# Gather rebalancing in a GNN message kernel: a second column-copied tile every sixteenth pair, a new DMA/ACT/DVE split of the first, and a reordered tail

A Trainium2 kernel in raw Bass, reviewed for correctness before it was run.

## The reference

~~~python
import numpy as np
import jax
import jax.numpy as jnp
def _softmax(x, axis=-1):
    return jax.nn.softmax(x, axis=axis)
def _gelu(x):
    return jax.nn.gelu(x, approximate=True)
def _silu(x):
    return jax.nn.silu(x)
def _sigmoid(x):
    return jax.nn.sigmoid(x)
def _layernorm(x, axis=-1, eps=1e-05):
    m = jnp.mean(x, axis=axis, keepdims=True)
    v = jnp.var(x, axis=axis, keepdims=True)
    return (x - m) / jnp.sqrt(v + eps)
def _scatter_add(tgt, idx, src, axis=0):
    return tgt.at[idx].add(src)
def _segment_sum(src, seg, n):
    return jax.ops.segment_sum(src, seg, n)
kernel_name = 'mk_gnn_resnorm_d1_gnn_r8_6c7342'
def setup_inputs(seed: int=0):
    np.random.seed(seed)
    _w = jnp.asarray
    def _rec_inputs():
        import jax
        import jax.numpy as jnp
        _gk = jax.random.key(seed)
        x = -0.0005121 + 1.001 * jax.random.normal(jax.random.fold_in(_gk, 1), (12500, 64), jnp.float32)
        _s = jax.random.randint(jax.random.fold_in(_gk, 2), (100000,), 0, 12500, jnp.int32)
        _d = jax.random.randint(jax.random.fold_in(_gk, 3), (100000,), 0, 12500, jnp.int32)
        _loop = jnp.arange(12500, dtype=jnp.int32)
        src = jnp.concatenate([_s, _d, _loop])
        dst = jnp.concatenate([_d, _s, _loop])
        _o = jnp.argsort(dst, stable=True)
        src = src[_o]
        dst = dst[_o]
        edge_attr_32 = 0.000216709 + 1.00012 * jax.random.normal(jax.random.fold_in(_gk, 12), (212500, 32), jnp.float32)
        return (x, src, dst, edge_attr_32)
    x, src, dst, edge_attr_32 = _rec_inputs()
    def _L0_gnn_setup():
        import jax, jax.numpy as jnp
        import numpy as np
        N_NODES = 6250
        N_EDGES = 100000
        D_NODE = 64
        D_EDGE = 32
        D_HID = 128
        def _mlp(x, W1, b1, W2, b2):
            return jax.nn.relu(x @ W1 + b1) @ W2 + b2
        key = jax.random.key(seed)
        ks = jax.random.split(key, 12)
        inp = {'nodes': jax.random.normal(ks[0], (N_NODES, D_NODE), dtype=jnp.float32), 'row': jax.random.randint(ks[1], (N_EDGES,), 0, N_NODES, dtype=jnp.int32), 'col': jax.random.randint(ks[2], (N_EDGES,), 0, N_NODES, dtype=jnp.int32), 'edge_features': jax.random.normal(ks[3], (N_EDGES, D_EDGE), dtype=jnp.float32)}
        d_in_msg = 2 * D_NODE + D_EDGE
        inp['mW1'] = jax.random.normal(ks[4], (d_in_msg, D_HID), dtype=jnp.float32) / np.sqrt(d_in_msg)
        inp['mb1'] = jnp.zeros((D_HID,), dtype=jnp.float32)
        inp['mW2'] = jax.random.normal(ks[5], (D_HID, D_NODE), dtype=jnp.float32) / np.sqrt(D_HID)
        inp['mb2'] = jnp.zeros((D_NODE,), dtype=jnp.float32)
        d_in_upd = 2 * D_NODE
        inp['uW1'] = jax.random.normal(ks[6], (d_in_upd, D_HID), dtype=jnp.float32) / np.sqrt(d_in_upd)
        inp['ub1'] = jnp.zeros((D_HID,), dtype=jnp.float32)
        inp['uW2'] = jax.random.normal(ks[7], (D_HID, D_NODE), dtype=jnp.float32) / np.sqrt(D_HID)
        inp['ub2'] = jnp.zeros((D_NODE,), dtype=jnp.float32)
        return inp
    _L0_gnn_all = _L0_gnn_setup()
    _L0_gnn_in = {k: v for k, v in _L0_gnn_all.items() if k in ('mW1', 'mb1', 'mW2', 'mb2', 'uW1', 'ub1', 'uW2', 'ub2')}
    del _L0_gnn_all
    return {'x': x, 'src': src, 'dst': dst, 'edge_attr_32': edge_attr_32, 'L0_gnn_mW1': _L0_gnn_in['mW1'], 'L0_gnn_mb1': _L0_gnn_in['mb1'], 'L0_gnn_mW2': _L0_gnn_in['mW2'], 'L0_gnn_mb2': _L0_gnn_in['mb2'], 'L0_gnn_uW1': _L0_gnn_in['uW1'], 'L0_gnn_ub1': _L0_gnn_in['ub1'], 'L0_gnn_uW2': _L0_gnn_in['uW2'], 'L0_gnn_ub2': _L0_gnn_in['ub2']}
def reference(x, src, dst, edge_attr_32, L0_gnn_mW1, L0_gnn_mb1, L0_gnn_mW2, L0_gnn_mb2, L0_gnn_uW1, L0_gnn_ub1, L0_gnn_uW2, L0_gnn_ub2):
    import jax
    import jax.numpy as jnp
    def _L0_gnn_ref(nodes, row, col, edge_features, mW1, mb1, mW2, mb2, uW1, ub1, uW2, ub2):
        import jax, jax.numpy as jnp
        import numpy as np
        N_NODES = 6250
        N_EDGES = 100000
        D_NODE = 64
        D_EDGE = 32
        D_HID = 128
        def _mlp(x, W1, b1, W2, b2):
            return jax.nn.relu(x @ W1 + b1) @ W2 + b2
        msg_in = jnp.concatenate([nodes[row], nodes[col], edge_features], axis=-1)
        messages = _mlp(msg_in, mW1, mb1, mW2, mb2)
        aggregated = jax.ops.segment_sum(messages, col, num_segments=nodes.shape[0])
        upd_in = jnp.concatenate([nodes, aggregated], axis=-1)
        return _mlp(upd_in, uW1, ub1, uW2, ub2)
    x = _layernorm(x + _L0_gnn_ref(x, src, dst, edge_attr_32, L0_gnn_mW1, L0_gnn_mb1, L0_gnn_mW2, L0_gnn_mb2, L0_gnn_uW1, L0_gnn_ub1, L0_gnn_uW2, L0_gnn_ub2), axis=-1)
    return x
_drawn_inputs = setup_inputs
def setup_inputs(seed=0):
    import zlib
    import numpy as np
    out = dict(_drawn_inputs(seed))
    spreads = {'L0_gnn_mb1': (0.0, 0.1),
     'L0_gnn_mb2': (0.0, 0.1),
     'L0_gnn_ub1': (0.0, 0.437),
     'L0_gnn_ub2': (0.0, 0.358)}
    factors = {}
    for name, (base, spread) in spreads.items():
        noise = np.random.default_rng([zlib.crc32(name.encode()), seed]).standard_normal(out[name].shape)
        drawn = base * np.exp(spread * noise) if base else spread * noise
        out[name] = jnp.asarray(drawn.astype(out[name].dtype))
    for name, factor in factors.items():
        out[name] = (out[name] * factor).astype(out[name].dtype)
    return out
~~~

## The kernel before

This version passed the check below.

Parts that the change does not touch are left out, as marked.

~~~python
from contextlib import ExitStack
from itertools import count as count_up
import concourse.bass as bass
from concourse import mybir
F32 = mybir.dt.float32
I32 = mybir.dt.int32
U8 = mybir.dt.uint8
ALU = mybir.AluOpType
ACT = mybir.ActivationFunctionType
AX_X = mybir.AxisListType.X
P = 128
N, E = 12500, 212500
D, DE, H = 64, 32, 128
EPS = 1e-5
TILES = 4
GE = TILES * P
PT = 2 * TILES
PW = PT * P
NG = -(-E // GE)
PAIRS = -(-E // PW)
SLOTS = 4
ITERS = PAIRS // SLOTS
LAST_PAIR = PAIRS - 1
LAST_COUNT = E - LAST_PAIR * PW
TAIL = LAST_COUNT - GE
ET = -(-E // P)
WIN = P - DE
WMAX = N - WIN
NC = 256
NP = NC // 2
CHUNKS = N // NC
LAST = (N - CHUNKS * NC) // 2
LAG = 6
ENDS = CHUNKS + 1 - (ITERS - LAG)
NEAR_END = PAIRS - 3
XC = PT * P
XN = N // XC
XLAST = (N - XN * XC) // 4
XL = 2
TABLE = [(q, P if q < XN else XLAST) for q in range(XN + 1)]
RAW = 6
FIRST = RAW + 1
PREP = 3
DFIRST = 6 * SLOTS
SI, SR = LAST_PAIR // 3, 3
ZEROS_ACT = (1, 3)
ZEROS_DVE = (0, 2, 4, 5, 6)
Q_FITS = 7
Q_WEIGHTS = 8
Q_DST = 4
Q_PAIRS = 8
X_AFTER = {0: 3, 1: 4, 3: 5, 5: 6}
CLEAR = 4096
ONES = 100
UPD, Y, SQUARES, SCALE, STORE, PUT = 0, 1, 2, 3, 4, 5
STAGES = ((UPD,), (Y,), (SQUARES,), (SCALE, PUT))
EARLY = 16
COL_FROM = 13
COL_TILE = PT - 1
COL_ROWS = 8
COL_ACT = 64
COL_LOAD = 16
COL_DVE = 24
COL_GROUP = 6
DVE_FROM = COL_ROWS + COL_ACT
WORD = 4
COL_MADE = 6
TAB = (PAIRS + 2) // 2
LAST_ROWS = TILES - 1
LAST_TILES = ((LAST_ROWS, P), (TILES, TAIL))
GR = H + 1
SUM_ROWS = -(-(N + P) // P) * P
assert RAW + SLOTS < COL_FROM <= EARLY and COL_MADE + 4 < COL_FROM < SLOTS * LAG
assert SLOTS < RAW < 2 * SLOTS and sorted(ZEROS_ACT + ZEROS_DVE) == list(range(-(-(XN + 1) // XL)))
assert PAIRS == SLOTS * ITERS == SI * SR + 1 and 0 < TAIL < P and LAST <= NP == P and len(STAGES) == SLOTS
assert N == 2 * (CHUNKS * NP + LAST) and N == 4 * (XN * 2 * P + XLAST) and ENDS == 3
def gnn_kernel(nc, x, xT, srcT, dst, dstT, edgeT, mW1, mb1, mW2T, mb2, uW1, ub1, uW2, ub2, out):
    table_src = nc.dram_tensor("table_src", (N, H), F32, kind="Internal").ap()
    table_dst = nc.dram_tensor("table_dst", (N, H), F32, kind="Internal").ap()
    sums_d = nc.dram_tensor("sums_d", (SUM_ROWS, GR), F32, kind="Internal").ap()
    with ExitStack() as ctx:
        def sb(name, shape, dt=F32):
            return ctx.enter_context(nc.sbuf_tensor(name, shape, dt))
        def pb(name, shape):
            return ctx.enter_context(nc.psum_tensor(name, shape, F32))
        def sem(name):
            return ctx.enter_context(nc.semaphore(name))
# ... lines 88 to 95 left out
        gath = sb("gath", [P, SLOTS, PW])
        onehot = sb("onehot", [P, SLOTS, PT * WIN])
        lhs = sb("lhs", [P, SLOTS, PW])
        rhs = sb("rhs", [P, SLOTS, H])
        xwin = sb("xwin", [D + 1, SLOTS, WIN])
        hid = sb("hid", [P, SLOTS, PW])
        deg = sb("deg", [P, SLOTS])
        place = sb("place", [P, PAIRS])
        lane = sb("lane", [P, 1])
        col_f = sb("col_f", [P, 2 * TAB])
        col_tab = sb("col_tab", [P, 2, P], I32)
        col_x = sb("col_x", [D, SLOTS, P])
        root = sb("root", [P, 1])
        ident = sb("ident", [P, P])
        iota = sb("iota", [P, WIN])
        ones = sb("ones", [P, P])
        w_src = sb("w_src", [P, H])
        w_dst = sb("w_dst", [D + 1, H])
        mw2t = sb("mw2t", [D, H])
        mb2c = sb("mb2c", [D, D + 1])
        uw1b = sb("uw1b", [D, H])
        w_agg = sb("w_agg", [H, H])
        w_x = sb("w_x", [D + 1, H])
        ub1c = sb("ub1c", [H, 1])
        uw2 = sb("uw2", [H, D])
# ... lines 121 to 191 left out
        raw_got = [sem(f"raw_got{i}") for i in range(RAW)]
        raw_zero = sem("raw_zero")
        raw_turned = sem("raw_turned")
        raw_copied = sem("raw_copied")
        raw_pre = sem("raw_pre")
        dst_b_in = [sem(f"dst_b_in{i}") for i in range(SLOTS)]
        edge_in = [sem(f"edge_in{i}") for i in range(SLOTS)]
        win_in = [sem(f"win_in{i}") for i in range(SLOTS)]
        first_wins = sem("first_wins")
        pe_steps = sem("pe_steps")
        rhs_made = sem("rhs_made")
        cols_listed = sem("cols_listed")
        cols_turned = sem("cols_turned")
        cols_tabled = sem("cols_tabled")
        cols_act = sem("cols_act")
        cols_dve = sem("cols_dve")
        col_zero = sem("col_zero")
        gath_zero = sem("gath_zero")
        rows_in = [sem(f"rows_in{i}") for i in range(SLOTS)]
        gathered = [sem(f"gathered{i}") for i in range(SLOTS)]
        last_made = sem("last_made")
        onehot_made = sem("onehot_made")
        lhs_made = sem("lhs_made")
        hsum_made = sem("hsum_made")
        hid_made = sem("hid_made")
# ... lines 217 to 254 left out
        def cols(start, count):
            return slice(start, start + count) if isinstance(start, int) else bass.ds(start, count)
        def pair(it, k, back=0):
            it, k = it + (k - back) // SLOTS, (k - back) % SLOTS
            p = it * SLOTS + k
            return None if isinstance(p, int) and not 0 <= p < PAIRS else (p, it, k)
        def is_last(p):
            return isinstance(p, int) and p == LAST_PAIR
        def hot(k, j, m):
# ... lines 264 to 269 left out
        def tiles_of(p):
            return [(first + j, m) for first, t, m in parts(p) for j in range(t)]
        def rows_of(p):
            return LAST_ROWS if is_last(p) else PT
        def count_of(p):
# ... lines 275 to 281 left out
        def pairs(eng, step, node, tail):
            for it in range(ITERS - 1):
                for k in range(SLOTS):
                    step(it, k)
                    if it >= LAG:
                        for stage in STAGES[k]:
                            node(it - LAG, stage, NP)
            def end(i, stage):
                c = ITERS - LAG + i
                node(c, stage, NP if c < CHUNKS else LAST, i)
            for k in range(SLOTS):
                step(ITERS - 1, k)
                for stage in STAGES[k]:
                    node(ITERS - 1 - LAG, stage, NP)
            tail(0)
            tail(1)
            tail(2)
            end(0, UPD)
            end(1, UPD)
            tail(3)
            end(2, UPD)
            end(0, Y)
            end(1, Y)
            end(2, Y)
            end(0, SQUARES)
            end(0, SCALE)
            end(1, SQUARES)
            end(0, PUT)
            end(1, SCALE)
            end(2, SQUARES)
            end(1, PUT)
            end(2, SCALE)
            end(2, PUT)
        def is_raw(p):
            return isinstance(p, int) and p < RAW
        def raw(r, j):
            return hid[:, r, j * D:(j + 1) * D] if r < SLOTS else raw_x[:, r - SLOTS, j, :]
        def has_cols(p):
            return COL_FROM <= p < PAIRS
        def col_tile(p):
            return LAST_ROWS if is_last(p) else COL_TILE
        def gathers_of(p):
            return rows_of(p) if is_last(p) else PT - has_cols(p)
        def got(p):
            return 16 * sum(gathers_of(q) for q in range(RAW, p + 1) if q % SLOTS == p % SLOTS)
        def col_batches(p):
            return sum(has_cols(q) for q in range(COL_FROM, p + 1))
        def col_before(p):
            return next((q for q in range(p - SLOTS, COL_FROM - 1, -SLOTS) if has_cols(q)), None)
        def has_rows(p):
            return COL_FROM <= p < LAST_PAIR
        def rows_got(p):
            return 16 * COL_ROWS * sum(has_rows(q) for q in range(p % SLOTS, p + 1, SLOTS))
        col_regs = count_up()
        def load_regs(eng, p, start, count):
            row, half = p % TAB, p // TAB
            regs = [eng.alloc_register(f"col{next(col_regs)}") for n in range(count)]
            for n in range(0, count, 32):
                eng.load(regs[n:n + 32], col_tab[row:row + 1, half, start + n:start + min(n + 32, count)])
            return regs
        def column(eng, reg, scaled):
            if not scaled:
                return xdeg[0:D, bass.ds(eng.snap(reg, donate=True, min_val=0, max_val=N - 1), 1)]
            at = eng.snap(reg, donate=True, min_val=0, max_val=(N - 1) * WORD, out_of_modulus=WORD)
            return xdeg[0:D, :].bitcast(U8)[:, bass.ds(at, WORD)].bitcast(F32)
        def copy_batch(eng, copy, k, start, regs):
            for n in range(0, len(regs), COL_GROUP):
                of = [column(eng, reg, start + n + j >= COL_ROWS) for j, reg in enumerate(regs[n:n + COL_GROUP])]
# ... lines 350 to 362 left out
        HALVES = (slice(0, DFIRST * PT), slice(DFIRST * PT, NG * TILES))
# ... lines 364 to 391 left out
        def store_rows(eng, phase, q, m):
# ... lines 393 to 396 left out
            else:
                to = (table_src, table_dst)[phase][q * XC:q * XC + 4 * m, :].rearrange("(p j) h -> p (j h)", j=4)
                of = rows[phase][0:m, q % SLOTS, 0:4 * H]
            eng.dma_start(to, of).then_inc(rows_stored[phase][q % SLOTS], 16)
        @block.sync
        def _(sp):
# ... lines 403 to 405 left out
            def load_pair(p, it, k):
                count = count_of(p)
                after(sp, pe_steps, steps_for_pre(p - SLOTS))
                sp.dma_start(lhs[WIN:P, k, 0:count], edgeT[:, cols(p * PW, count)]).then_inc(edge_in[k], 16)
                here = dst[cols(p * PW, count)].rearrange("(a n) -> a n", a=1)
                sp.dma_start(dst_t[0:WIN, k, 0:count], here.broadcast_to([WIN, count])).then_inc(dst_b_in[k], 16)
# ... lines 412 to 461 left out
            def load_rows(p, k):
# ... lines 463 to 465 left out
                if not has_rows(p - SLOTS):
                    sp.wait_ge(gath_zero, p - COL_FROM + 1)
                let(sp)
                for n, reg in enumerate(load_regs(sp, p, 0, COL_ROWS)):
# ... lines 470 to 512 left out
        def _(pool):
            def then(n, ins):
                ins.then_inc(consts, 1)
                pool.wait_ge(consts, n)
            then(1, nc.gpsimd.memset(ones[:, :], 1.0))
# ... lines 518 to 531 left out
            for r in range(RAW):
                for j in range(PT):
                    pool.indirect_dma_start(raw(r, j), None, x, src_by_tile(r, j, P)).then_inc(raw_got[r], 16)
            pool.wait_ge(fits_ready, 1)
            fit = pool.value_load(fits[0:1, 0:1], min_val=0, max_val=1)
            stored(pool, 0)
            def step(it, k):
# ... lines 539 to 546 left out
                for j, m in tiles_of(p)[0:gathers_of(p)]:
                    pool.indirect_dma_start(gath[0:m, k, j * H:(j + 1) * H], None, table_src, src_by_tile(p, j, m)).then_inc(gathered[k], 16)
            with pool.If(fit == 1):
                pool.wait_ge(idx_rest_in, 16)
                pairs(pool, step, lambda *chunk: None, lambda i: None)
            with pool.Else():
# ... lines 553 to 564 left out
                def tile(t, m):
# ... lines 566 to 569 left out
                    for got, table, ix, done in ((g_src, table_src, g_isrc, g_src_got), (g_dst, table_dst, g_idst, g_dst_got),
                                                 (g_old, sums_d, g_idst, g_old_got)):
                        pool.indirect_dma_start(got[0:m, :], None, table,
                                                bass.IndirectOffsetOnAxis(ap=ix[0:m, :], axis=0)).then_inc(done, 16)
                    pool.wait_ge(g_done, t + 1)
                    let(pool)
                    pool.indirect_dma_start(sums_d, bass.IndirectOffsetOnAxis(ap=g_iout[0:m, :], axis=0),
                                            g_new[0:m, :], None).then_inc(g_put, 16)
                tiles(pool, tile)
        @block.tensor
        def _(pe):
# ... lines 581 to 604 left out
            for q, m in TABLE:
# ... lines 606 to 615 left out
                if q == Q_WEIGHTS:
                    pe.wait_ge(node_w_in, 16 * 7)
                    nc.tensor.matmul(ps_node[:, 0:H], mw2t[:, :], uw1b[:, :], start=True, stop=True)
                    nc.tensor.matmul(ps_node[0:D + 1, H:2 * H], mb2c[:, :], uw1b[:, :], start=True, stop=True).then_inc(node_w, 1)
            pe.wait_ge(fits_ready, 1)
            fit = pe.value_load(fits[0:1, 0:1], min_val=0, max_val=1)
            def pre(p, it, k):
# ... lines 623 to 625 left out
                pe.wait_ge(rhs_made, p + 1)
                if is_raw(p):
                    pe.wait_ge(raw_copied, p + 1)
                    pe.wait_ge(raw_zero, 1)
                    for j in range(PT):
                        nc.tensor.matmul(to[:, j * H:(j + 1) * H], lhs[:, k, j * P:(j + 1) * P], rhs[:, k, :], start=True, stop=False)
                        mm = nc.tensor.matmul(to[:, j * H:(j + 1) * H], raw_t[:, j * P:(j + 1) * P], w_src[:, :], start=False, stop=True)
                    mm.then_inc(raw_pre, 1)
                    return
                pe.wait_ge(hsum_made, p - 1)
                for j, m in tiles_of(p):
                    by_cols = has_cols(p) and (j == col_tile(p) or j == TILES and is_last(p))
                    mm = nc.tensor.matmul(to[0:m, j * H:(j + 1) * H], lhs[:, k, j * P:j * P + m], rhs[:, k, :], start=True,
                                          stop=not by_cols)
                    if by_cols:
                        if p == COL_FROM:
                            pe.wait_ge(col_zero, 1)
                        if j == col_tile(p):
                            pe.wait_ge(cols_act, col_batches(p) + is_last(p))
                            pe.wait_ge(cols_dve, 2 * col_batches(p))
                        of = col_x[:, k if j == col_tile(p) else PAIRS % SLOTS, 0:m]
                        mm = nc.tensor.matmul(to[0:m, j * H:(j + 1) * H], of, w_src[0:D, :], start=False, stop=True)
                return mm
            def summing(p, it, k):
                bank = ps_sum[k % 2]
                pe.wait_ge(hid_made, p + 1)
                if is_last(p):
                    pe.wait_ge(last_made, len(LAST_TILES))
                pe.wait_ge(onehot_made, p + 1)
                after(pe, added, 2 * (p - 1))
                pe.wait_ge(rhs_made, min(p + SLOTS, PAIRS) if isinstance(p, int) else p + SLOTS)
                for j, m in tiles_of(p):
                    nc.tensor.matmul(bank[:, 0:WIN], hid[0:m, k, j * H:(j + 1) * H], hot(k, j, m),
                                     start=(j == 0), stop=(m == TAIL or j == PT - 1))
                return nc.tensor.matmul(bank[:, P:P + WIN], deg[0:WIN, k:k + 1].broadcast_to([WIN, P]), ident[0:WIN, 0:WIN],
                                        start=True, stop=True)
            def step(it, k):
                before = pair(it, k, 1)
                if it * SLOTS + k == COL_MADE + 1:
                    pe.wait_ge(cols_listed, 2)
                    for half in range(2):
                        ins = nc.tensor.transpose(ps_node[0:TAB, half * P:(half + 1) * P], col_f[:, half * TAB:(half + 1) * TAB], ident[:, :])
                    ins.then_inc(cols_turned, 1)
                if before and is_raw(before[0]):
                    turn_raw(before[0])
                if pair(it, k, 2):
                    done = summing(*pair(it, k, 2))
                if before and is_raw(before[0]):
                    pre(*before)
                if pair(it, k, -1) and not is_raw(pair(it, k, -1)[0]):
                    done = pre(*pair(it, k, -1))
                if pair(it, k, -PREP):
                    done = window(*pair(it, k, -PREP))
                done.then_inc(pe_steps, 1)
            def tail(i):
                if i in (0, 2):
                    summing(*pair(ITERS, 0, 2 - i // 2)).then_inc(pe_steps, 1)
            def node(c, k, m, i=0, general=False):
                bank = ps_ends[i]
                if k == UPD:
                    if general:
                        pe.wait_ge(g_copied, 2 * (N // P + 1))
                    else:
                        done = {CHUNKS - 1: NEAR_END, CHUNKS: PAIRS}[c] if isinstance(c, int) and c >= CHUNKS - 1 else (c + (LAG - 1)) * SLOTS
                        pe.wait_ge(added, 2 * done)
                        if i:
                            pe.wait_ge(hsum_made, PAIRS - 1)
# ... lines 693 to 696 left out
                    nc.tensor.matmul(bank[:, 0:2 * m], w_agg[:, :], agg[:, at], start=True, stop=False)
                    nc.tensor.matmul(bank[:, 0:2 * m], w_x[:, :], xdeg[0:D + 1, at], start=False, stop=True).then_inc(upd_pre, 1)
                if k == Y:
                    if c == 0:
# ... lines 701 to 709 left out
            with pe.If(fit == 1):
# ... lines 711 to 713 left out
                mm.then_inc(first_wins, 1)
                pe.wait_ge(rows_out[0], len(TABLE))
                pairs(pe, step, node, tail)
            with pe.Else():
                pe.wait_ge(rows_out[0], len(TABLE))
                pe.wait_ge(w_dst_in, 32)
                for q, m in TABLE:
                    make_rows(1, q, m)
                def tile(t, m):
                    pe.wait_ge(g_e_in, t * 16 + 16)
                    pe.wait_ge(g_col, t + 1)
                    nc.tensor.matmul(ps_pre[0][0:m, 0:H], g_e[:, 0:m], g_w, start=True, stop=True)
                    nc.tensor.transpose(ps_turn[0][0:m, 0:m], g_col_b[0:m, 0:m], ident[0:m, 0:m]).then_inc(g_mm, 1)
                    pe.wait_ge(g_ready, t + 1)
                    nc.tensor.matmul(ps_sum[0][0:m, 0:GR], g_same[0:m, 0:m], g_h[0:m, :], start=True, stop=True).then_inc(g_comb, 1)
                tiles(pe, tile)
                def part(b, m):
                    pe.wait_ge(g_back, b * 16 + 16)
                    after(pe, g_copied, 2 * b)
                    nc.tensor.transpose(ps_turn[0][:, 0:m], g_old[0:m, 0:H], ident[0:m, 0:m])
                    nc.tensor.transpose(ps_turn[1][0:D + 1, 0:m], g_old[0:m, GR - D - 1:GR], ident[0:m, 0:m]).then_inc(g_turn, 1)
                blocks(pe, part)
                all_nodes(pe, lambda c, k, m: node(c, k, m, 0, True), looped=False)
        @block.scalar
        def _(act):
            act.dma_start(w_src[0:D, :], mW1[0:D, :]).then_inc(weights_in, 16)
            act.wait_ge(consts, 7)
            nc.scalar.activation(root[:, :], eps[:, :], ACT.Sqrt)
            def zeros(i):
                to = xdeg[D:P, i * XL * XC:min((i + 1) * XL * XC, N)]
                nc.scalar.activation(to, ones[D:P, 0:1].broadcast_to([P - D, to.shape[1]]), ACT.Copy, scale=0.0).then_inc(xdeg_zero_act, 1)
            edge_w = mW1[2 * D:, :].rearrange("p (a h) -> p a h", a=1).broadcast_to([DE, SLOTS, H])
            small = [(rhs[WIN:P, :, :], edge_w, edge_w_in)] + [(to, a, node_w_in) for to, a in (
# ... lines 747 to 750 left out
            for to, of, done in small:
                act.dma_start(to, of).then_inc(done, 16)
            for i in ZEROS_ACT:
                zeros(i)
            def copy_raw(p):
                act.wait_ge(raw_turned, p + 1)
                after(act, raw_pre, p)
                nc.scalar.copy(raw_t[0:D, :], ps_pre[p % 2][0:D, :]).then_inc(raw_copied, 1)
            def copy_window(p, it, k):
                act.wait_ge(first_wins, 1) if isinstance(p, int) and p < PREP else act.wait_ge(pe_steps, steps_for_window(p))
                after(act, added, 2 * (p - SLOTS))
                nc.scalar.copy(rhs[0:WIN, k, :], win(p, k)).then_inc(rhs_made, 1)
            def copy_rows(q, m):
                act.wait_ge(rows_made, q + 1)
                after(act, rows_stored[0][q % SLOTS], q // SLOTS * 16)
                width = XC if m == P else 4 * H
                nc.scalar.copy(rows[0][0:m, q % SLOTS, 0:width], ps_pre[q % 2][0:m, 0:width]).then_inc(rows_out[0], 1)
            for q, m in TABLE:
                copy_rows(q, m)
                if q in X_AFTER:
                    load_x(act, X_AFTER[q])
                if q == Q_WEIGHTS:
                    act.wait_ge(node_w, 1)
                    nc.scalar.copy(w_agg[:, :], ps_node[:, 0:H]).then_inc(node_w_out, 1)
                    nc.scalar.copy(w_x[D:D + 1, :], ps_node[D:D + 1, H:2 * H]).then_inc(node_w_out, 1)
            act.wait_ge(fits_ready, 1)
            fit = act.value_load(fits[0:1, 0:1], min_val=0, max_val=1)
# ... lines 778 to 781 left out
            def relu_raw(p):
                after(act, pe_steps, steps_for_sum(p - SLOTS))
                act.wait_ge(raw_pre, p + 1)
                nc.scalar.activation(hid[:, p % SLOTS, :], ps_pre[p % 2][:, :], ACT.Relu).then_inc(hid_made, 1)
                act.wait_ge(hid_made, p + 1)
                act.sem_inc(hsum_made, 1)
# ... lines 788 to 791 left out
            def relu_last(p, it, k):
                act.wait_ge(pe_steps, steps_for_pre(p))
                for j, m in LAST_TILES:
                    at = slice(j * H, (j + 1) * H)
                    nc.scalar.activation(hid[0:m, k, at], ps_pre[k % 2][0:m, at], ACT.Relu).then_inc(last_made, 1)
            def step(it, k):
                before = pair(it, k, 1)
# ... lines 799 to 801 left out
                elif before:
                    relu(*before)
                p = it * SLOTS + k
                to = (k + 2) % SLOTS
                if has_cols(p + 2):
                    if p + 2 == COL_FROM:
                        first_regs(p + 2)
                    held = act_regs.pop() + load_regs(act, p + 2, COL_ROWS + COL_LOAD, COL_LOAD)
                    copy_batch(act, nc.scalar.copy, to, COL_ROWS, held)
                    for start in range(COL_ROWS + 2 * COL_LOAD, DVE_FROM, COL_LOAD):
                        done = copy_batch(act, nc.scalar.copy, to, start, load_regs(act, p + 2, start, COL_LOAD))
                    done.then_inc(cols_act, 1)
                if p + 2 >= COL_FROM and has_cols(p + 3):
                    first_regs(p + 3)
                if p + 2 == LAST_PAIR:
                    act.wait_ge(pe_steps, steps_for_pre(PAIRS - SLOTS))
                    let(act)
                    held = load_regs(act, PAIRS, 0, TAIL)
                    copy_batch(act, nc.scalar.copy, PAIRS % SLOTS, 0, held).then_inc(cols_act, 1)
                if pair(it, k, 1 - PREP) and pair(it, k, 1 - PREP)[0] >= PREP:
                    copy_window(*pair(it, k, 1 - PREP))
            def tail(i):
                if i == 0:
                    relu_last(*pair(ITERS, 0, 1))
                if i == 1:
# ... lines 827 to 849 left out
            with act.Else():
                for q, m in TABLE:
                    store_rows(act, 1, q, m)
                def part(b, m):
                    act.wait_ge(g_turn, b + 1)
                    at = cols(b * P, m)
                    nc.scalar.copy(agg[:, at], ps_turn[0][:, 0:m]).then_inc(g_copied, 1)
                    nc.scalar.copy(xdeg[D:D + 1, at], ps_turn[1][D:D + 1, 0:m]).then_inc(g_copied, 1)
                act.wait_ge(cleared, 2)
                blocks(act, part)
                all_nodes(act, node)
        @block.vector
        def _(dve):
            steps = [0]
            def link(ins):
                steps[0] += 1
                ins.then_inc(chain, 1)
                dve.wait_ge(chain, steps[0])
            def zeros(i):
                nc.vector.memset(xdeg[D:P, i * XL * XC:min((i + 1) * XL * XC, N)], 0.0).then_inc(xdeg_zero_dve, 1)
            nc.vector.memset(cent[D:D + 2, :], 0.0).then_inc(cent_zero, 1)
            for i in ZEROS_DVE[0:2]:
                zeros(i)
                if i == 0:
                    nc.vector.memset(w_src[D:P, :], 0.0).then_inc(xdeg_zero_dve, 1)
            nc.vector.memset(raw_t[D:P, :], 0.0).then_inc(raw_zero, 1)
            nc.vector.memset(col_x[:, :, 0:COL_ROWS], 0.0).then_inc(col_zero, 1)
            zeros(ZEROS_DVE[2])
            nc.vector.memset(agg[:, 0:CLEAR], 0.0).then_inc(cleared, 1)
# ... lines 879 to 885 left out
            for lo, hi, ba in sets:
                link(nc.vector.tensor_scalar(lo, lo, float(WMAX), None, ALU.min))
                link(nc.vector.tensor_tensor(hi, hi, lo, ALU.subtract))
                link(nc.vector.tensor_scalar(hi, hi, float(WIN - 1), 0.0, ALU.subtract, ALU.max))
                nc.vector.tensor_reduce(ba, hi, AX_X, ALU.add).then_inc(bad_made, 1)
            low_by_row = low[:, :].rearrange("p (a r) -> p a r", a=1).broadcast_to([SI, SI, SR])
            diagonal = ident[0:SI, 0:SI].rearrange("p (i a) -> p i a", a=1).broadcast_to([SI, SI, SR])
# ... lines 893 to 899 left out
            link(nc.vector.tensor_tensor(latest[:, :], latest[:, :], ps_sum[0][0:1, PAIRS:PAIRS + 1], ALU.add))
            nc.vector.tensor_scalar(fits[:, :], latest[:, :], 0.0, None, ALU.is_equal).then_inc(fits_ready, 1)
            nc.vector.tensor_copy(start_i[:, :], ps_sum[0][0:1, 0:PAIRS])
            link(nc.vector.tensor_copy(start_b[:, :], ps_sum[0][:, 0:PAIRS]))
# ... lines 904 to 918 left out
            def onehots(p, it, k):
                after(dve, pe_steps, steps_for_sum(p - SLOTS))
                for first, t, m in parts(p):
# ... lines 922 to 924 left out
                    ins = nc.vector.tensor_tensor(to, nums.broadcast_to([m, t, WIN]), at.broadcast_to([m, t, WIN]), ALU.is_equal)
                ins.then_inc(onehot_made, 1)
            def turned(p, it, k):
                count = count_of(p)
# ... lines 929 to 931 left out
                nc.vector.tensor_scalar(whole, whole.bitcast(I32), place[0:WIN, cols(p, 1)], 0.0, ALU.is_equal,
                                        ALU.add, accum_out=deg[0:WIN, k:k + 1]).then_inc(lhs_made, 1)
            for p in range(2):
                turned(p, 0, p)
                onehots(p, 0, p)
            nc.vector.memset(agg[:, CLEAR:N], 0.0).then_inc(cleared, 1)
            dve.wait_ge(fits_ready, 1)
            fit = dve.value_load(fits[0:1, 0:1], min_val=0, max_val=1)
            def add_gathered(p, it, k):
                if isinstance(p, int) and p == RAW:
                    dve.wait_ge(hsum_made, RAW)
                dve.wait_ge(pe_steps, steps_for_pre(p))
                dve.wait_ge(gathered[k], got(p))
                if has_rows(p):
                    dve.wait_ge(rows_in[k], rows_got(p))
                if is_last(p):
                    dve.wait_ge(last_made, len(LAST_TILES))
                at = slice(0, rows_of(p) * H)
                nc.vector.tensor_tensor(hid[:, k, at], ps_pre[k % 2][:, at], gath[:, k, at], ALU.add).then_inc(hsum_made, 1)
                if COL_FROM <= p + SLOTS < COL_FROM + SLOTS:
                    dve.wait_ge(hsum_made, p + 1)
                    nc.vector.memset(gath[:, k, COL_TILE * H:PW], 0.0).then_inc(gath_zero, 1)
            starts = {}
            def load_starts(p):
                regs = [dve.alloc_register(f"start{p + i}") for i in range(SLOTS)]
                dve.load(regs, start_i[0:1, p:p + SLOTS])
                starts.update((p + i, reg) for i, reg in enumerate(regs))
            def place_sums(p):
                at = bass.ds(dve.snap(starts.pop(p), donate=True, min_val=0, max_val=WMAX), WIN)
                dve.lower_ap(agg[:, at])
                dve.lower_ap(xdeg[D:D + 1, at])
                return at
            def add_sums(p, it, k, at=None):
                if at is None:
                    at = place_sums(p)
                dve.wait_ge(pe_steps, steps_for_sum(p))
                after(dve, added, 2 * p)
                nc.vector.tensor_tensor(agg[:, at], agg[:, at], ps_sum[k % 2][:, 0:WIN], ALU.add).then_inc(added, 1)
                nc.vector.tensor_tensor(xdeg[D:D + 1, at], xdeg[D:D + 1, at], ps_sum[k % 2][D:D + 1, P:P + WIN],
                                        ALU.add).then_inc(added, 1)
            def step(it, k):
                if isinstance(it, int) and (it, k) == (1, 0):
                    relative(1)
                before = pair(it, k, 1)
                if before and not is_raw(before[0]):
                    add_gathered(*before)
                if not (isinstance(it, int) and pair(it, k)[0] < 2):
                    onehots(*pair(it, k))
                p = it * SLOTS + k
                if p % SLOTS == SLOTS - 1:
                    load_starts(p - SLOTS + 1)
                at = place_sums(p - 3) if p >= 3 else None
                if p == COL_MADE:
                    dve.wait_ge(idx_last_in, 16)
                    for at_f, at_i in ((slice(0, LAST_PAIR), slice(COL_TILE, LAST_PAIR * PT, PT)),
                                       (slice(LAST_PAIR, 2 * TAB), slice(LAST_PAIR * PT + LAST_ROWS, LAST_PAIR * PT + LAST_ROWS + 2 * TAB - LAST_PAIR))):
                        nc.vector.tensor_copy(col_f[:, at_f], idx_all[:, at_i]).then_inc(cols_listed, 1)
                if p == COL_MADE + 2:
                    dve.wait_ge(cols_turned, 1)
                    for half in range(2):
                        for at_c, scale in ((slice(0, COL_ROWS), 1.0), (slice(COL_ROWS, P), float(WORD))):
                            nc.vector.tensor_scalar(col_tab[0:TAB, half, at_c], ps_node[0:TAB, half * P + at_c.start:half * P + at_c.stop],
                                                    scale, None, ALU.mult).then_inc(cols_tabled, 1)
                if has_cols(p + 1):
                    to, start = (k + 1) % SLOTS, DVE_FROM + COL_DVE
                    done = copy_batch(dve, nc.vector.tensor_copy, to, start, load_regs(dve, p + 1, start, P - start))
                    if is_last(p + 1):
                        done = copy_batch(dve, nc.vector.tensor_copy, to, 0, load_regs(dve, p + 1, 0, COL_ROWS))
                    done.then_inc(cols_dve, 1)
                if has_cols(p + 2):
                    wait_cols(dve, p + 2)
                after_this = pair(it, k, -1)
                if after_this and after_this[0] >= 2:
                    turned(*after_this)
                if pair(it, k, 3):
                    add_sums(*pair(it, k, 3), at)
                if has_cols(p + 2):
                    to = (k + 2) % SLOTS
                    held = load_regs(dve, p + 2, DVE_FROM, COL_DVE)
                    copy_batch(dve, nc.vector.tensor_copy, to, DVE_FROM, held).then_inc(cols_dve, 1)
            def tail(i):
                if i == 0:
                    add_gathered(*pair(ITERS, 0, 1))
                if i == 1:
                    add_sums(*pair(ITERS, 0, 3))
                if i == 2:
                    add_sums(*pair(ITERS, 0, 2))
                if i == 3:
                    add_sums(*pair(ITERS, 0, 1))
            def node(c, k, m, i=0):
                whole = [m, 2, D]
                if k == SCALE:
                    dve.wait_ge(dev_made, c + 1)
                    after(dve, out_stored[i], 0 if i else c * 16)
                    nc.vector.reciprocal(stat[0:m, i, 0, :], stat[0:m, i, 3, :]).then_inc(inv_made, 1)
                    dve.wait_ge(inv_made, c + 1)
                    inv = stat[0:m, i, 0, :].rearrange("p (j a) -> p j a", a=1)
# ... lines 1029 to 1035 left out
            for i, w in enumerate((uw2, cent)):
                m = w.shape[0]
                nc.vector.scalar_tensor_tensor(out=w[:, :], in0=total[0:m, i:i + 1].broadcast_to([m, D]), scalar=-1.0 / D,
                                               in1=w[:, :], op0=ALU.mult, op1=ALU.add).then_inc(centred, 1)
            with dve.If(fit == 1):
                pairs(dve, step, node, tail)
            with dve.Else():
# ... lines 1043 to 1045 left out
                for q, m in TABLE:
                    dve.wait_ge(rows_made, len(TABLE) + q + 1)
                    after(dve, rows_stored[1][q % SLOTS], q // SLOTS * 16)
                    n = PT if m == P else 4
                    nc.vector.tensor_tensor(rows[1][0:m, q % SLOTS, 0:n * H].rearrange("p (j h) -> p j h", j=n),
                                            ps_pre[q % 2][0:m, 0:n * H].rearrange("p (j h) -> p j h", j=n),
                                            mb1b[0:m, :].rearrange("p (a h) -> p a h", a=1).broadcast_to([m, n, H]),
                                            ALU.add).then_inc(rows_out[1], 1)
                stored(dve, 1)
                nc.vector.memset(g_new, 0.0).then_inc(g_zero, 1)
# ... lines 1056 to 1058 left out
                def tile(t, m):
                    def then(ins, n):
                        ins.then_inc(g_step, 1)
                        dve.wait_ge(g_step, t * 10 + n)
                    dve.wait_ge(g_idst_in, t * 16 + 16)
# ... lines 1064 to 1078 left out
                    dve.wait_ge(g_comb, t + 1)
                    nc.vector.tensor_tensor(g_new[0:m, :], g_old[0:m, :], ps_sum[0][0:m, 0:GR], ALU.add).then_inc(g_done, 1)
                tiles(dve, tile)
                all_nodes(dve, node)
def kernel(**inputs):
# ... lines 1084 to 1099 left out
    for name, a in zip(names, laid):
        a = _np.ascontiguousarray(a)
        arrays[f"in_{name}_dram"] = a
        args.append(nc.dram_tensor(f"in_{name}_dram", a.shape, _mybir.dt.from_np(a.dtype), kind="ExternalInput").ap())
    args.append(nc.dram_tensor("out_0_dram", (N, D), F32, kind="ExternalOutput").ap())
# ... lines 1105 to 1108 left out
~~~

## The change

The change takes more work off the indirect gathers. For twelve pairs spaced sixteen apart, tile 6 is no longer gathered: its 128 source columns are copied from `xdeg` into `two_x` in pieces of eight, ACT on even steps and DVE on odd ones, and the tensor engine multiplies them by `w_src`. The existing column tile is re-split into 12 rows by DMA, 60 columns on ACT and 56 on DVE. The closing node chunks are interleaved with the last pair steps so that the tail overlaps better.

~~~diff
--- before.py
+++ after.py
@@ -56,21 +56,28 @@
 STAGES = ((UPD,), (Y,), (SQUARES,), (SCALE, PUT))
 EARLY = 16
 COL_FROM = 13
 COL_TILE = PT - 1
-COL_ROWS = 8
-COL_ACT = 64
-COL_LOAD = 16
-COL_DVE = 24
+COL_ROWS = 12
+COL_ACT = 60
+COL_LOAD = 20
+COL_DVE = 28
 COL_GROUP = 6
 DVE_FROM = COL_ROWS + COL_ACT
 WORD = 4
 COL_MADE = 6
-TAB = (PAIRS + 2) // 2
+TWO_EVERY = 16
+TWO_AT = 12
+TWO_FIRST = 28
+TWO_TILE = COL_TILE - 1
+TWO_PART = 8
+TWO_PAIRS = list(range(TWO_FIRST, LAST_PAIR, TWO_EVERY))
+TAB = -(-(PAIRS + 1 + len(TWO_PAIRS)) // 2)
 LAST_ROWS = TILES - 1
 LAST_TILES = ((LAST_ROWS, P), (TILES, TAIL))
 GR = H + 1
 SUM_ROWS = -(-(N + P) // P) * P
+assert TWO_FIRST - TWO_EVERY - 1 >= COL_FROM - 2 and TWO_FIRST % TWO_EVERY == TWO_AT and TWO_AT % 2 == 0 and TWO_EVERY * TWO_PART == P
 assert RAW + SLOTS < COL_FROM <= EARLY and COL_MADE + 4 < COL_FROM < SLOTS * LAG
 assert SLOTS < RAW < 2 * SLOTS and sorted(ZEROS_ACT + ZEROS_DVE) == list(range(-(-(XN + 1) // XL)))
 assert PAIRS == SLOTS * ITERS == SI * SR + 1 and 0 < TAIL < P and LAST <= NP == P and len(STAGES) == SLOTS
 assert N == 2 * (CHUNKS * NP + LAST) and N == 4 * (XN * 2 * P + XLAST) and ENDS == 3
@@ -104,8 +111,9 @@
         lane = sb("lane", [P, 1])
         col_f = sb("col_f", [P, 2 * TAB])
         col_tab = sb("col_tab", [P, 2, P], I32)
         col_x = sb("col_x", [D, SLOTS, P])
+        two_x = sb("two_x", [D, 2, P])
         root = sb("root", [P, 1])
         ident = sb("ident", [P, P])
         iota = sb("iota", [P, WIN])
         ones = sb("ones", [P, P])
@@ -200,8 +208,10 @@
         first_wins = sem("first_wins")
         pe_steps = sem("pe_steps")
         rhs_made = sem("rhs_made")
         cols_listed = sem("cols_listed")
+        two_act = sem("two_act")
+        two_dve = sem("two_dve")
         cols_turned = sem("cols_turned")
         cols_tabled = sem("cols_tabled")
         cols_act = sem("cols_act")
         cols_dve = sem("cols_dve")
@@ -292,37 +302,55 @@
             for k in range(SLOTS):
                 step(ITERS - 1, k)
                 for stage in STAGES[k]:
                     node(ITERS - 1 - LAG, stage, NP)
+            end(0, UPD)
             tail(0)
             tail(1)
+            end(0, Y)
+            end(1, UPD)
             tail(2)
-            end(0, UPD)
-            end(1, UPD)
+            end(0, SQUARES)
+            end(1, Y)
             tail(3)
             end(2, UPD)
-            end(0, Y)
-            end(1, Y)
+            end(0, SCALE)
+            end(0, PUT)
+            end(1, SQUARES)
             end(2, Y)
-            end(0, SQUARES)
-            end(0, SCALE)
-            end(1, SQUARES)
-            end(0, PUT)
             end(1, SCALE)
+            end(1, PUT)
             end(2, SQUARES)
-            end(1, PUT)
             end(2, SCALE)
             end(2, PUT)
         def is_raw(p):
             return isinstance(p, int) and p < RAW
         def raw(r, j):
             return hid[:, r, j * D:(j + 1) * D] if r < SLOTS else raw_x[:, r - SLOTS, j, :]
+        def is_two(p):
+            return p in TWO_PAIRS
+        def two_for(p):
+            at = p + 2 + (TWO_AT - p - 2) % TWO_EVERY
+            return at if is_two(at) else None
+        def two_start(p):
+            return (TWO_EVERY - 1 - (two_for(p) - 2 - p)) // 2 * TWO_PART
+        def two_parts(p):
+            return (TWO_PAIRS.index(p) + 1) * (TWO_EVERY // 2)
+        def copy_two(eng, copy, p, first, done):
+            at, start = two_for(p), first + two_start(p)
+            regs = load_regs(eng, PAIRS + 1 + TWO_PAIRS.index(at), start, TWO_PART)
+            of = [column(eng, reg, start + j >= COL_ROWS) for j, reg in enumerate(regs)]
+            for col in of:
+                eng.lower_ap(col)
+            for j, col in enumerate(of):
+                ins = copy(two_x[:, at // TWO_EVERY % 2, start + j:start + j + 1], col)
+            ins.then_inc(done, 1)
         def has_cols(p):
             return COL_FROM <= p < PAIRS
         def col_tile(p):
             return LAST_ROWS if is_last(p) else COL_TILE
         def gathers_of(p):
-            return rows_of(p) if is_last(p) else PT - has_cols(p)
+            return rows_of(p) if is_last(p) else PT - has_cols(p) - is_two(p)
         def got(p):
             return 16 * sum(gathers_of(q) for q in range(RAW, p + 1) if q % SLOTS == p % SLOTS)
         def col_batches(p):
             return sum(has_cols(q) for q in range(COL_FROM, p + 1))
@@ -634,10 +662,15 @@
                     return
                 pe.wait_ge(hsum_made, p - 1)
                 for j, m in tiles_of(p):
                     by_cols = has_cols(p) and (j == col_tile(p) or j == TILES and is_last(p))
+                    two = is_two(p) and j == TWO_TILE
                     mm = nc.tensor.matmul(to[0:m, j * H:(j + 1) * H], lhs[:, k, j * P:j * P + m], rhs[:, k, :], start=True,
-                                          stop=not by_cols)
+                                          stop=not by_cols and not two)
+                    if two:
+                        pe.wait_ge(two_act, two_parts(p))
+                        pe.wait_ge(two_dve, two_parts(p))
+                        nc.tensor.matmul(to[0:m, j * H:(j + 1) * H], two_x[:, p // TWO_EVERY % 2, :], w_src[0:D, :], start=False, stop=True)
                     if by_cols:
                         if p == COL_FROM:
                             pe.wait_ge(col_zero, 1)
                         if j == col_tile(p):
@@ -661,9 +694,9 @@
                                         start=True, stop=True)
             def step(it, k):
                 before = pair(it, k, 1)
                 if it * SLOTS + k == COL_MADE + 1:
-                    pe.wait_ge(cols_listed, 2)
+                    pe.wait_ge(cols_listed, 3)
                     for half in range(2):
                         ins = nc.tensor.transpose(ps_node[0:TAB, half * P:(half + 1) * P], col_f[:, half * TAB:(half + 1) * TAB], ident[:, :])
                     ins.then_inc(cols_turned, 1)
                 if before and is_raw(before[0]):
@@ -810,8 +843,10 @@
                     copy_batch(act, nc.scalar.copy, to, COL_ROWS, held)
                     for start in range(COL_ROWS + 2 * COL_LOAD, DVE_FROM, COL_LOAD):
                         done = copy_batch(act, nc.scalar.copy, to, start, load_regs(act, p + 2, start, COL_LOAD))
                     done.then_inc(cols_act, 1)
+                if p >= TWO_FIRST - TWO_EVERY - 1 and p % 2 == 0 and two_for(p):
+                    copy_two(act, nc.scalar.copy, p, 0, two_act)
                 if p + 2 >= COL_FROM and has_cols(p + 3):
                     first_regs(p + 3)
                 if p + 2 == LAST_PAIR:
                     act.wait_ge(pe_steps, steps_for_pre(PAIRS - SLOTS))
@@ -945,9 +980,14 @@
                 if has_rows(p):
                     dve.wait_ge(rows_in[k], rows_got(p))
                 if is_last(p):
                     dve.wait_ge(last_made, len(LAST_TILES))
-                at = slice(0, rows_of(p) * H)
+                if is_two(p):
+                    at = slice(TWO_TILE * H, COL_TILE * H)
+                    nc.vector.tensor_copy(hid[:, k, at], ps_pre[k % 2][:, at])
+                    at = slice(COL_TILE * H, PW)
+                    nc.vector.tensor_tensor(hid[:, k, at], ps_pre[k % 2][:, at], gath[:, k, at], ALU.add)
+                at = slice(0, (TWO_TILE if is_two(p) else rows_of(p)) * H)
                 nc.vector.tensor_tensor(hid[:, k, at], ps_pre[k % 2][:, at], gath[:, k, at], ALU.add).then_inc(hsum_made, 1)
                 if COL_FROM <= p + SLOTS < COL_FROM + SLOTS:
                     dve.wait_ge(hsum_made, p + 1)
                     nc.vector.memset(gath[:, k, COL_TILE * H:PW], 0.0).then_inc(gath_zero, 1)
@@ -982,10 +1022,12 @@
                     load_starts(p - SLOTS + 1)
                 at = place_sums(p - 3) if p >= 3 else None
                 if p == COL_MADE:
                     dve.wait_ge(idx_last_in, 16)
-                    for at_f, at_i in ((slice(0, LAST_PAIR), slice(COL_TILE, LAST_PAIR * PT, PT)),
-                                       (slice(LAST_PAIR, 2 * TAB), slice(LAST_PAIR * PT + LAST_ROWS, LAST_PAIR * PT + LAST_ROWS + 2 * TAB - LAST_PAIR))):
+                    twos = slice(PAIRS + 1, PAIRS + 1 + len(TWO_PAIRS))
+                    two_i = slice(TWO_FIRST * PT + TWO_TILE, LAST_PAIR * PT, TWO_EVERY * PT)
+                    for at_f, at_i in ((twos, two_i), (slice(0, LAST_PAIR), slice(COL_TILE, LAST_PAIR * PT, PT)),
+                                       (slice(LAST_PAIR, PAIRS + 1), slice(LAST_PAIR * PT + LAST_ROWS, LAST_PAIR * PT + LAST_ROWS + 2))):
                         nc.vector.tensor_copy(col_f[:, at_f], idx_all[:, at_i]).then_inc(cols_listed, 1)
                 if p == COL_MADE + 2:
                     dve.wait_ge(cols_turned, 1)
                     for half in range(2):
@@ -1008,13 +1050,15 @@
                 if has_cols(p + 2):
                     to = (k + 2) % SLOTS
                     held = load_regs(dve, p + 2, DVE_FROM, COL_DVE)
                     copy_batch(dve, nc.vector.tensor_copy, to, DVE_FROM, held).then_inc(cols_dve, 1)
+                if p >= TWO_FIRST - TWO_EVERY - 1 and p % 2 == 1 and two_for(p):
+                    copy_two(dve, nc.vector.tensor_copy, p, P // 2, two_dve)
             def tail(i):
                 if i == 0:
+                    add_sums(*pair(ITERS, 0, 3))
+                if i == 1:
                     add_gathered(*pair(ITERS, 0, 1))
-                if i == 1:
-                    add_sums(*pair(ITERS, 0, 3))
                 if i == 2:
                     add_sums(*pair(ITERS, 0, 2))
                 if i == 3:
                     add_sums(*pair(ITERS, 0, 1))
~~~

## The check

The check is the build for the chip, then a run in the instruction-level simulator with its race detector on. The run must end, and the outputs must be finite and agree with the reference within bounds. The ways it can end:

A. it passes
B. a data race: two accesses to the same memory (SBUF, PSUM or DRAM) that nothing orders, a PSUM bank conflict among them
C. a semaphore race: a wait that different increments can meet, or an increment or clear that is not ordered with a wait and can change what the wait sees
D. deadlock or hang: instructions wait on each other for ever, whether the build finds the cycle, the simulator stops, or the run times out
E. NaN or inf turns up in an output or on the way
F. wrong values: finite, but they differ from the reference by more than the check allows
G. a read of memory that was never written or still holds another tile's data, or an access out of bounds
H. the build refuses the kernel: no space, an operand or instruction that the hardware rules do not allow, or a check of the builder such as low-precision accumulation
I. the chip stops the program with an error

## The review, before the run

**Constants.** PAIRS = 208, LAST_PAIR = 207, PT = 8. `TWO_PAIRS` = 28, 44, …, 204, which is 12 entries. `TAB = -(-(208+1+12)//2)` = 111, so `col_f` has 2·TAB = 222 columns.

**Index table (least trusted).** Three copies fill `col_f`:
- `twos` fills columns 209..220; `two_i` runs 230, 358, …, 1638, also 12 entries.
- `slice(0, LAST_PAIR)` fills 0..206.
- `slice(LAST_PAIR, PAIRS + 1)` fills 207..208.

Together they write columns 0..220. Column 221 has no writer in the code shown.

The old code ended in `slice(LAST_PAIR, 2 * TAB)`, which filled the padding column too. The new end is exact, and 221 is odd.

The PE then runs `nc.tensor.transpose(ps_node[0:TAB, half * P:...], col_f[:, half * TAB:(half + 1) * TAB], ident)`. For half 1 this reads columns 111..221, so the unwritten fp32 column goes through the array. Simulator memory starts as NaN, so `ps_node[110, 128:256]` becomes NaN.

DVE next reads `ps_node[0:TAB, ...]` and converts that row to int32. No `load_regs` ever uses entry 221; the largest is `PAIRS + 1 + 11` = 220. The final output would therefore be clean. The danger is a NaN, or an unwritten read, on the way, at PE step 7.

**cols_listed.** Three increments meet `wait_ge(cols_listed, 3)`. Safe.

**Re-split.** ACT copies 12..32, 32..52 and 52..72. DVE copies 72..100 and 100..128. SP brings rows 0..12. `rows_got`, the `col_x` zeros and the scale boundary all follow `COL_ROWS`. ACT now holds 40 registers at once instead of 32; DVE's largest load falls from 32 to 28. Probably fits.

**two_x parts.** (10−p)%16 gives starts 0, 8, …, 56 on each parity. Pair 28 gets ACT parts at p = 12..26 and DVE parts at p = 11..25, eight each. `two_parts(28)` = 8, and each later pair adds 8 to both sides. `pre(28)` runs in PE step 27, so nothing waits in a circle. DVE's first read of `col_tab` follows `wait_cols(dve, 13)` at p = 11.

**two_x reuse.** `p // 16 % 2` alternates. The slot of pair `at` is rewritten from step at+15, while `pre(at)` ran in PE step at−1. DVE's `after(dve, pe_steps, steps_for_sum(p - SLOTS))` and ACT's window waits on `pe_steps` cover this.

**Gathers.** Two-pairs gather six tiles, and `got` uses the same `gathers_of`. `add_gathered` copies tile 6, adds tile 7 and then tiles 0..5. The increment sits on the last of three in-order DVE instructions, as in `copy_batch`.

**PSUM group.** Tile 6 is start=True/stop=False, then start=False/stop=True, before tile 7 opens. Safe.

**Tail.** DVE now runs add_sums(205), add_gathered(207), add_sums(206), add_sums(207). `summing(206)` needs `added` 410, reached in step 207. `summing(207)` needs 412, reached in the new tail(0). ACT's `relu_last` comes before DVE's add_gathered(207). No cycle found.

`end(1, UPD)` now precedes `summing(207)` on the PE, so it relies on `pe.wait_ge(hsum_made, PAIRS - 1)`. That covers pair 206 and the even `ps_pre`, but not the odd one that pair 207 still uses. It is safe if `ps_ends[1]` lies in the even buffer, as that wait suggests; the declaration is not shown. The `agg` reads keep their old `added` thresholds.

**Space.** `two_x` adds 1 KiB per partition and `col_f` 48 bytes, in an SBUF that already looks quite full. Two semaphores are added.

**Numerics.** The same products are summed in fp32. No concern.

The one suspicion that no line closes is column 221. A simulator that only looked at final outputs would let it through.

Chances: A 0.26, B 0.05, C 0.01, D 0.02, E 0.34, F 0.02, G 0.26, H 0.03, I 0.01.

Forecast: E

## The result

The version produced NaN or inf.

~~~text
NonfiniteError: ps_node has 12 nan elements, 0.9009009009009009%
~~~

## The repair

A later version passed the same check. Against the failing version:

~~~diff
--- before.py
+++ after.py
@@ -689,19 +689,19 @@
                 pe.wait_ge(rhs_made, min(p + SLOTS, PAIRS) if isinstance(p, int) else p + SLOTS)
                 for j, m in tiles_of(p):
                     nc.tensor.matmul(bank[:, 0:WIN], hid[0:m, k, j * H:(j + 1) * H], hot(k, j, m),
                                      start=(j == 0), stop=(m == TAIL or j == PT - 1))
                 return nc.tensor.matmul(bank[:, P:P + WIN], deg[0:WIN, k:k + 1].broadcast_to([WIN, P]), ident[0:WIN, 0:WIN],
                                         start=True, stop=True)
             def step(it, k):
                 before = pair(it, k, 1)
                 if it * SLOTS + k == COL_MADE + 1:
-                    pe.wait_ge(cols_listed, 3)
+                    pe.wait_ge(cols_listed, 4)
                     for half in range(2):
                         ins = nc.tensor.transpose(ps_node[0:TAB, half * P:(half + 1) * P], col_f[:, half * TAB:(half + 1) * TAB], ident[:, :])
                     ins.then_inc(cols_turned, 1)
                 if before and is_raw(before[0]):
                     turn_raw(before[0])
                 if pair(it, k, 2):
                     done = summing(*pair(it, k, 2))
                 if before and is_raw(before[0]):
                     pre(*before)
@@ -1020,19 +1020,20 @@
                 p = it * SLOTS + k
                 if p % SLOTS == SLOTS - 1:
                     load_starts(p - SLOTS + 1)
                 at = place_sums(p - 3) if p >= 3 else None
                 if p == COL_MADE:
                     dve.wait_ge(idx_last_in, 16)
                     twos = slice(PAIRS + 1, PAIRS + 1 + len(TWO_PAIRS))
                     two_i = slice(TWO_FIRST * PT + TWO_TILE, LAST_PAIR * PT, TWO_EVERY * PT)
                     for at_f, at_i in ((twos, two_i), (slice(0, LAST_PAIR), slice(COL_TILE, LAST_PAIR * PT, PT)),
-                                       (slice(LAST_PAIR, PAIRS + 1), slice(LAST_PAIR * PT + LAST_ROWS, LAST_PAIR * PT + LAST_ROWS + 2))):
+                                       (slice(LAST_PAIR, PAIRS + 1), slice(LAST_PAIR * PT + LAST_ROWS, LAST_PAIR * PT + LAST_ROWS + 2)),
+                                       (slice(2 * TAB - 1, 2 * TAB), slice(0, 1))):
                         nc.vector.tensor_copy(col_f[:, at_f], idx_all[:, at_i]).then_inc(cols_listed, 1)
                 if p == COL_MADE + 2:
                     dve.wait_ge(cols_turned, 1)
                     for half in range(2):
                         for at_c, scale in ((slice(0, COL_ROWS), 1.0), (slice(COL_ROWS, P), float(WORD))):
                             nc.vector.tensor_scalar(col_tab[0:TAB, half, at_c], ps_node[0:TAB, half * P + at_c.start:half * P + at_c.stop],
                                                     scale, None, ALU.mult).then_inc(cols_tabled, 1)
                 if has_cols(p + 1):
                     to, start = (k + 1) % SLOTS, DVE_FROM + COL_DVE
~~~

## Which parts matter

Each of these was run through the same check:

- only the part of the repair at lines 698 to 698 (from `pe.wait_ge(cols_listed, 3)`) of the failing version: deadlocked ("DeadlockException: Deadlock detected! / simulate(): machine quiescent with 13 timeline(s) still parked — deadlock: /   core 0 I-14287: parked on SemWait { wait: SyncWait { sync_type: semaphore, id: 188, ant_name: Some("hsum_made"), wait_mode: sem_ge_imm, wait_value: Some(9), wait_reg: None }, receive_overhead_ns: 8 }")
- only the part of the repair at lines 1029 to 1029 (from `(slice(LAST_PAIR, PAIRS + 1), slice(LAST_PAIR * PT + LAST_ROWS, LAST_P`) of the failing version: passed the check

## Why

**The fault.** The padding column at the end of `col_f` lost its writer. There are 208 pairs and `TWO_PAIRS` has 12 entries, so `TAB = -(-(PAIRS + 1 + len(TWO_PAIRS)) // 2)` is 111 and `col_f` has 222 columns. The vector engine's three copies at `p == COL_MADE` cover these columns:

- `twos`: 209 to 220.
- `slice(0, LAST_PAIR)`: 0 to 206.
- `slice(LAST_PAIR, PAIRS + 1)`: 207 and 208.

Nothing writes column 221. The passing version had 209 entries in 210 columns, and its last copy ended at `2 * TAB`, so the spare column was filled along with the rest. The change ends that copy at `PAIRS + 1` and adds an exact range for the twos, 221 entries in all, against a table rounded up to an even size.

**How the message arises.**

1. The vector engine runs the three copies in step 6, and `pe.wait_ge(cols_listed, 3)` is met in PE step 7.
2. The PE transposes two halves of 111 columns. Half 1 reads columns 111 to 221, so column 221 lands in row 110 of `ps_node`. Unwritten simulator memory is NaN.
3. In vector step 8, `nc.vector.tensor_scalar(col_tab[0:TAB, half, at_c], ...)` takes each half in two column slices, 0 to 11 and then 12 to 127.

The first slice of half 1 is 111 rows by 12 columns, or 1332 elements. One bad row gives 12, and 12/1332 is 0.9009 %, the printed figure. The transpose's whole output for that half would give 128 of 14208, the same percentage but a different count. The count therefore points to the vector engine's read of `ps_node`.

**The repair.** `(slice(2 * TAB - 1, 2 * TAB), slice(0, 1))` copies an index that is already loaded into column 221. That line alone passed, so it is what removes the NaN. It removes the uninitialised read at its source. No result depended on the value: the largest entry passed to `load_regs` is `PAIRS + 1 + 11` = 220, which is row 109 of half 1.

`pe.wait_ge(cols_listed, 4)` does not remove the NaN. Alone, it waits for four increments where three are made. In code order:

- The PE stops in step 7, ahead of its transposes.
- The vector engine then stops in step 8 at `dve.wait_ge(cols_turned, 1)`, which those transposes would meet.
- `add_gathered(8)`, in vector step 9, would bring `hsum_made` to 9 and is never reached.

The printed waiter on `hsum_made` at 9 is thus downstream. No printed wait that an engine can reach at that point has that value, so its engine is not settled.

Together with the new copy, the raised wait covers the fourth increment directly. Why the copy passed with the wait left at 3 is also not settled. One possible reason is that `pre(7)`, in PE step 6, reads what `turned(7)` makes later in vector step 6, after all the copies; the wait that would show this is left out.

The column re-split, the `two_x` copies and the tail order play no part in the fault. With them unchanged, the repaired version passed.

## On a chip

By the code, it would do no harm to the output: column 221 would hold whatever bytes were in SBUF, the transpose would carry them into row 110 of half 1, and no `load_regs` call reads that entry. The Trainium skill's TensorE page gives the transpose as `in.T @ identity`, so the bad column should reach only its own output row, which agrees with the 12 elements reported; nothing was run on a chip.

## The review in hindsight

The review was right in cause and letter. The deciding step was to count the column ranges against `2 * TAB`: "Together they write columns 0..220. Column 221 has no writer in the code shown." It also saw that the old end at `2 * TAB` had filled the padding, and that only row 110 of half 1 would go bad.

One point was loose. It placed the danger "on the way, at PE step 7". The 12 elements fit the 12-column read by the vector engine in step 8 instead, so the transpose let the NaN through.

It gave E only 0.34, with A and G at 0.26 each. Nothing in the code shown decides whether the simulator objects to a dead NaN, or under which heading, so that spread was reasonable.

## What to carry to other kernels

When a table's size is rounded up, add up the ranges that fill it and compare them with the range the next instruction reads, padding included. A change from a copy that runs to the end of the buffer to one that runs to the last entry can leave a column unwritten. The simulator here stopped on a NaN in an entry nobody uses, so a clean output path is no ground for forecasting a pass. When the wait on a counted semaphore is raised, add the writer with it: raising the wait without the fourth copy deadlocked.
